# A change to a kernel

A Trainium2 kernel in raw Bass. Each change is traced through the code before it is run; then its result is given, and at the end why.

## The inputs

From the reference program:

~~~python
kernel_name = 'mk_decoder_postln_d1_seqx_r8_1a380c'
~~~

The reference program's inputs, by name, type and shape:

~~~text
x: float32 [2, 256, 512]
ctx_4096: float32 [2, 512, 512]
L0_attn_in_proj_w: float32 [18560, 512]
L0_attn_conv_w: float32 [10240, 1, 4]
L0_attn_conv_b: float32 [10240]
L0_attn_dt_bias: float32 [128]
L0_attn_D: float32 [128]
L0_attn_norm_w: float32 [8192]
L0_attn_out_proj_w: float32 [512, 8192]
L0_xattn_Wq_w: float32 [512, 512]
L0_xattn_Wq_b: float32 [512]
L0_xattn_Wk_w: float32 [512, 512]
L0_xattn_Wk_b: float32 [512]
L0_xattn_fn_w: float32 [512]
L0_xattn_qn_w: float32 [512]
L0_xattn_kn_w: float32 [512]
L0_ffn_qweight_gu: uint32 [64, 2752]
L0_ffn_qzeros_gu: uint32 [4, 344]
L0_ffn_scales_gu: float32 [4, 2752]
L0_ffn_g_idx_gu: int32 [512]
L0_ffn_qweight_down: uint32 [172, 512]
L0_ffn_qzeros_down: uint32 [10, 64]
L0_ffn_scales_down: float32 [10, 512]
L0_ffn_g_idx_down: int32 [1376]
~~~

## The kernel

This version passes the check below. Parts that the changes do not touch are left out, as marked.

~~~python
from contextlib import ExitStack
import numpy as np
import concourse.bass as bass
from concourse import mybir
ALU = mybir.AluOpType
ACT = mybir.ActivationFunctionType
F32 = mybir.dt.float32
F32R = mybir.dt.float32r
BF16 = mybir.dt.bfloat16
P = 128
BATCH, SEQ, HID = 2, 256, 512
TOK = BATCH * SEQ
KT = HID // P
TT = TOK // P
HEADS, HEAD_DIM, STATE, GROUPS, TAPS = 128, 64, 128, 8, 4
# ... lines 16 to 18 left out
BLK = 3 * P
# ... lines 20 to 24 left out
CHUNKS = [(c, min(c + 512, 2 * FF)) for c in range(0, 2 * FF, 512)]
FTILES = [(HID * b + k, min(P, (FF - HID * b) // KT)) for b in range(3) for k in range(KT)]
LN_EPS, GATE_EPS, RMS_EPS = 1e-5, 1e-5, 1e-6
def reach(eng, sem, value):
    if not (isinstance(value, int) and value <= 0):
        eng.wait_ge(sem, value)
def split_product(nc, out, w_hi, w_lo, x_hi, x_lo, first, last, extra=False):
    pairs = ((w_hi, x_hi), (w_hi, x_lo), (w_lo, x_hi))
    for n, (w, x) in enumerate(pairs):
# ... lines 34 to 36 left out
def mamba(nc, ctx, dram, out_acc, feat, k_t, ident, neg_half):
    sem = lambda name: ctx.enter_context(nc.semaphore(name))
# ... lines 39 to 55 left out
    ld_w = [sem("ld_w0"), sem("ld_w1")]
    ld_rows = [sem(f"ld_rows{q}") for q in range(4)]
    with ExitStack() as part:
        sb = lambda name, shape, dt=F32: part.enter_context(nc.sbuf_tensor(name, shape, dt))
        xt = sb("xt", [P, KT, TOK])
        d_row = sb("d_row", [P, HEADS])
# ... lines 62 to 69 left out
        dexp = sb("dexp", [P, TOK])
        dln = sb("dln", [P, TOK])
        dpos = sb("dpos", [P, TOK])
        dt_h = sb("dt_h", [P, TOK])
        cs = sb("cs", [P, TOK])
        dsum, da, rest1, rest2 = dpos, dabs, dexp, dln
        tables = {"gu": (4, 2 * FF, 86), "dn": (10, HID, P)}
        flat, flat_rest, flat3, packed, nibbles, zeros = {}, {}, {}, {}, {}, {}
        for m, (groups, cols, parts) in tables.items():
            n = groups * cols // P
            flat[m] = sb(f"flat_{m}", [P, n])
            flat_rest[m] = sb(f"flat_rest_{m}", [P, 2, n])
            flat3[m] = sb(f"flat3_{m}", [P, 3, n], BF16)
            words = groups * cols // PACK // parts
            packed[m] = sb(f"packed_{m}", [parts, words], mybir.dt.uint32)
            nibbles[m] = sb(f"nibbles_{m}", [parts, PACK * words], mybir.dt.uint32)
            zeros[m] = sb(f"zeros_{m}", [parts, PACK * words], BF16)
        ld_tab, tab_s, tab_out = sem("ld_tab"), {m: sem(f"tab_{m}") for m in tables}, sem("tab_out")
        wk = sb("wk", [P, KT, HID])
        rows = sb("k_rows", [P, 3, HID])
        neg_half8 = sb("neg_half8", [P, 8])
        ssf, msf, rf = sb("ssf", [P, 8]), sb("msf", [P, 8]), sb("rf", [P, 8])
        ssk, msk, rk = sb("ssk", [P, 8]), sb("msk", [P, 8]), sb("rk", [P, 8])
        fn = sb("fn", [P, 2, HID])
        src_t = sb("src_t", [P, 2, KT, P])
        kb = sb("kb", [P, 2, HID])
        scratch = sb("scratch", [P, HID], BF16)
        mov6 = sb("mov6", [P, 6, TOK], BF16)
        sta6 = sb("sta6", [P, 6, TOK], BF16)
        pre = sb("pre", [P, 2, TOK])
        v = sb("v", [P, 2, TOK])
        th = sb("th", [P, 2, TOK])
        bc = sb("bc", [P, 2, 2, TOK])
        ld_const, ld_out, ld_dt = sem("ld_const"), sem("ld_out"), sem("ld_dt")
        ld_x = [sem(f"ld_x{kt}") for kt in range(KT)]
        ld_side = [sem("ld_side_b"), sem("ld_side_c")]
        x_hi_s, x_lo_s, dt_split, dt_mm, small = [sem(n) for n in "x_hi_s x_lo_s dt_split dt_mm small_s".split()]
        side_hi, side_lo, side_mm = sem("side_hi"), sem("side_lo"), sem("side_mm")
# ... lines 108 to 114 stand in the diff
        consts = ((neg_half8, "neg_half8"), (neg_a, "neg_a"), (dt_bias, "dt_bias"), (ident, "ident"), (conv_w, "conv_w"),
                  (conv_b, "conv_b"), (mask, "mask"), (norm_w, "norm_w"),
                  (ones_row, "ones_row"), (neg_half, "neg_half"), (ones2, "ones2"))
        all_consts = 16 * (len(consts) + 1)
        def over_groups(eng, step):
            step(0, 0)
            step(1, 1)
            with eng.Fori(2, GROUPS - 2, 2) as g:
                step(g, 0)
                step(g + 1, 1)
            step(GROUPS - 2, 0)
            step(GROUPS - 1, 1)
        with nc.Block() as block:
            @block.sync
            def _(sp):
# ... lines 130 to 135 stand in the diff
                        reach(sp, side_lo, 2 * g + s - 1)
# ... lines 137 to 150 stand in the diff
                    sp.wait_ge(tab_s[m], 5 + PACK + 1)
                    for r in range(3):
                        sp.dma_start(dram[f"scale3_{m}"][r].rearrange("(p n) -> p n", p=P), flat3[m][:, r, :])\
                            .then_inc(tab_out, 16)
                    sp.dma_start(dram[f"zero_{m}"].rearrange("(p n) -> p n", p=zeros[m].shape[0]), zeros[m][:])\
                        .then_inc(tab_out, 16)
                for n in range(2):
                    sp.dma_start(raw_main[:, n, :], dram["w_main"][n]).then_inc(ld_w[n], 16)
                sp.wait_ge(dt_dve, 14)
                sp.dma_start(dram["mov_rows"], mov6[:]).then_inc(rows_out, 16)
                sp.dma_start(dram["sta_rows"], sta6[:]).then_inc(rows_out, 16)
                sp.wait_ge(rows_out, 32)
                for q in range(4):
                    for dst, src in ((mov, "mov_rows"), (sta, "sta_rows")):
                        sp.dma_start(dst[32 * q:32 * q + 6, :, :],
                                     dram[src][4 * q:4 * q + 4].rearrange("h r t -> r h t")).then_inc(ld_rows[q], 16)
                sp.wait_ge(ld_out, 16)
                sp.wait_ge(tab_out, 16 * 8)
            @block.tensor
            def _(pe):
                def project(bank, k):
                    for kt in range(KT):
                        ks = slice(kt * P, kt * P + P)
                        ins = split_product(nc, banks[bank][:], w_hi[:, k, ks], w_lo[:, k, ks], x_hi[:, kt, :],
                                            x_lo[:, kt, :], kt == 0, kt == KT - 1)
                    return ins
                def scores(g, buf):
                    reach(pe, bc_s, 2 * g + 2)
                    reach(pe, cb_s, 2 * g)
                    for b in range(BATCH):
                        o = b * SEQ
                        nc.tensor.matmul(banks[2 + b][:, 0:SEQ], bc[:, buf, 0, o:o + P], bc[:, buf, 1, o:o + SEQ],
                                         start=True, stop=True)
                        nc.tensor.matmul(banks[2 + b][:, SEQ:BLK], bc[:, buf, 0, o + P:o + SEQ],
                                         bc[:, buf, 1, o + P:o + SEQ], start=True, stop=True).then_inc(cb_mm, 1)
                def transpose_features(buf):
                    for kt in range(KT):
                        ins = nc.tensor.transpose(banks[5][:, kt * P:kt * P + P], fn[:, buf, kt * P:kt * P + P],
                                                  ident[:])
                    ins.then_inc(k_tr, 1)
                def keys(g, buf):
                    reach(pe, k_src, g + 1)
                    reach(pe, k_b, g)
                    for kt in range(KT):
                        ins = nc.tensor.matmul(banks[6][:], src_t[:, buf, kt, :], wk[:, kt, :], start=(kt == 0),
                                               stop=(kt == KT - 1))
                    ins.then_inc(k_mm, 1)
                def transpose_keys(g, buf):
                    reach(pe, k_n, g + 1)
                    reach(pe, k_out, g)
                    for kt in range(KT):
                        ins = nc.tensor.transpose(banks[7][:, kt * P:kt * P + P], kb[:, buf, kt * P:kt * P + P],
                                                  ident[:])
                    ins.then_inc(k_tr2, 1)
                pe.wait_ge(dt_split, 2)
                for kt in range(KT):
                    pe.wait_ge(x_lo_s, kt + 1)
                    ks = slice(kt * P, kt * P + P)
                    ins = split_product(nc, banks[4][:], w_hi[:, 2, ks], w_lo[:, 2, ks], x_hi[:, kt, :],
                                        x_lo[:, kt, :], kt == 0, kt == KT - 1)
                ins.then_inc(dt_mm, 1)
                def step(g, buf):
                    for s in range(2):
                        reach(pe, side_hi, 2 * g + s + 1)
                        reach(pe, side_lo, 2 * g + s + 1)
                        reach(pe, pre_s, 2 * g + s - 1)
                        project(s, s).then_inc(side_mm, 1)
                        if s == 0 and not (isinstance(g, int) and g <= 1):
                            transpose_keys(g - 2, buf)
                    if isinstance(g, int) and g == 0:
                        pe.wait_ge(ld_const, all_consts)
                        pe.wait_ge(dt_dve, 3)
                        for t in range(TT):
                            nc.tensor.transpose(banks[4][:, t * P:t * P + P], dt_h[:, t * P:t * P + P], ident[:])\
                                .then_inc(dt_tr, 1)
                        pe.wait_ge(ld_wk, 64)
                    reach(pe, f_n, g + 1)
                    reach(pe, k_src, g)
                    transpose_features(buf)
                    if not (isinstance(g, int) and g == 0):
                        scores(g - 1, 1 - buf)
                    keys(g, buf)
                over_groups(pe, step)
                transpose_keys(GROUPS - 2, 0)
                scores(GROUPS - 1, 1)
# ... lines 236 to 244 stand in the diff
                    act.wait_ge(ld_x[kt], 16)
                    nc.scalar.activation(x_hi[:, kt, :], xt[:, kt, :], ACT.Copy).then_inc(x_hi_s, 1)
                def halve(g, s):
                    reach(act, ld_side[s], 16 * g + 16)
                    reach(act, side_mm, 2 * g + s - 1)
                    nc.scalar.activation(w_hi[:, s, :], raw[:, s, :], ACT.Copy).then_inc(side_hi, 1)
                def take_scores(g):
                    for b in range(BATCH):
                        reach(act, cb_mm, 2 * g + b + 1)
                        nc.scalar.activation(cb[:, bass.ds(g, 1), b, :].rearrange("p a n -> p (a n)"),
                                             banks[2 + b][:, 0:BLK], ACT.Copy).then_inc(cb_s, 1)
                halve(0, 0)
                halve(0, 1)
                act.wait_ge(ld_const, all_consts)
                act.wait_ge(dt_mm, 1)
                nc.scalar.activation(dabs[:], banks[4][:], ACT.Abs, bias=dt_bias[:]).then_inc(dt_act, 1)
                act.wait_ge(dt_act, 1)
# ... lines 262 to 273 stand in the diff
                                         ACT.Copy).then_inc(k_out, 1)
                def square_keys(g, buf):
                    reach(act, k_b, g + 1)
                    act.wait_ge(f_sq, 8)
                    reach(act, k_sq, g)
                    nc.scalar.activation(scratch[:], kb[:, buf, :], ACT.Square, accum_out=ssk[:, bass.ds(g, 1)])\
                        .then_inc(k_sq, 1)
                def step(g, buf):
                    m = 2 * g
                    for s in range(2):
                        reach(act, side_mm, m + s + 1)
                        reach(act, v_s, 8 * g - 1 + s)
                        nc.scalar.activation(pre[:, s, :], banks[s][:], ACT.Copy).then_inc(pre_s, 1)
                        if not (isinstance(g, int) and g == GROUPS - 1):
                            halve(g + 1, s)
                        if s == 0 and not (isinstance(g, int) and g == 0):
                            square_keys(g - 1, 1 - buf)
# ... lines 291 to 297 stand in the diff
                    def tanh(s):
                        reach(act, v_s, 8 * g + 7 + s)
                        reach(act, bc_s, m + s - 1)
                        nc.scalar.activation(th[:, s, :], v[:, s, :], ACT.Tanh).then_inc(th_s, 1)
                    reach(act, k_tr, g + 1)
                    reach(act, k_mm, g - 1)
                    nc.scalar.activation(src_t[:, buf].rearrange("p a b -> p (a b)"), banks[5][:], ACT.Copy)\
# ... lines 305 to 310 stand in the diff
                square_keys(GROUPS - 1, 1)
                take_keys(GROUPS - 2)
                take_scores(GROUPS - 1)
                take_keys(GROUPS - 1)
            @block.vector
            def _(dve):
                dve.wait_ge(dt_split, 1)
                nc.vector.tensor_tensor(w_lo[:, 2, :], raw[:, 2, :], w_hi[:, 2, :].bitcast(F32), ALU.subtract)\
                    .then_inc(dt_split, 1)
                for kt in range(KT):
                    dve.wait_ge(x_hi_s, kt + 1)
                    nc.vector.tensor_tensor(x_lo[:, kt, :], xt[:, kt, :], x_hi[:, kt, :].bitcast(F32),
                                            ALU.subtract).then_inc(x_lo_s, 1)
                def halve(g, s):
                    reach(dve, ld_side[s], 16 * g + 16)
                    reach(dve, side_hi, 2 * g + s + 1)
                    reach(dve, side_mm, 2 * g + s - 1)
                    nc.vector.tensor_tensor(w_lo[:, s, :], raw[:, s, :], w_hi[:, s, :].bitcast(F32), ALU.subtract)\
                        .then_inc(side_lo, 1)
                halve(0, 0)
                halve(0, 1)
                dve.wait_ge(ld_const, all_consts)
                nc.vector.tensor_scalar(conv_w[:], conv_w[:], 0.5, None, ALU.mult).then_inc(small, 1)
                nc.vector.tensor_scalar(conv_b[:], conv_b[:], 0.5, None, ALU.mult).then_inc(small, 1)
                nc.vector.tensor_copy(d_col[0:64, :], d_row[0:64, 0:HEADS:2]).then_inc(small, 1)
                nc.vector.tensor_copy(d_col[64:P, :], d_row[64:P, 1:HEADS:2]).then_inc(small, 1)
                nc.vector.tensor_copy(ident16[:], ident[:]).then_inc(small, 1)
                for half in range(2):
                    nc.vector.tensor_copy(mask16[:, half, :], mask[:]).then_inc(small, 1)
                dve.wait_ge(small, 7)
                dve.wait_ge(dt_act, 1)
                nc.vector.tensor_scalar(dpos[:], banks[4][:], dt_bias[:], 0.0, ALU.add, ALU.max).then_inc(dt_dve, 1)
                dve.wait_ge(dt_act, 3)
                dve.wait_ge(dt_dve, 1)
                nc.vector.tensor_tensor(dsum[:], dpos[:], dln[:], ALU.add).then_inc(dt_dve, 1)
                dve.wait_ge(dt_dve, 2)
                nc.vector.tensor_scalar(dt_h[:], dsum[:], 0.001, 100.0, ALU.max, ALU.min).then_inc(dt_dve, 1)
                def split_table(m):
                    done, f, rest, parts = tab_s[m], flat[m], flat_rest[m], flat3[m]
                    nc.vector.tensor_copy(parts[:, 0, :], f[:]).then_inc(done, 1)
                    dve.wait_ge(done, 1)
                    nc.vector.tensor_tensor(rest[:, 0, :], f[:], parts[:, 0, :], ALU.subtract).then_inc(done, 1)
                    dve.wait_ge(done, 2)
                    nc.vector.tensor_copy(parts[:, 1, :], rest[:, 0, :]).then_inc(done, 1)
                    dve.wait_ge(done, 3)
                    nc.vector.tensor_tensor(rest[:, 1, :], rest[:, 0, :], parts[:, 1, :], ALU.subtract)\
                        .then_inc(done, 1)
                    dve.wait_ge(done, 4)
                    nc.vector.tensor_copy(parts[:, 2, :], rest[:, 1, :]).then_inc(done, 1)
                    for r in range(PACK):
                        nc.vector.tensor_scalar(nibbles[m][:, r::PACK], packed[m][:], 4 * r, 15,
# ... lines 362 to 370 stand in the diff
                    nc.vector.scalar_tensor_tensor(out=fn[:, buf, :],
                                                   in0=feat[:, bass.ds(g, 1), :].rearrange("p a n -> p (a n)"),
                                                   scalar=rf[:, bass.ds(g, 1)], in1=rows[:, 0, :], op0=ALU.mult,
                                                   op1=ALU.mult).then_inc(f_n, 1)
                def bias_keys(g, buf):
                    reach(dve, k_mm, g + 1)
                    reach(dve, k_tr2, g - 1)
                    reach(dve, k_n, g - 1)
                    nc.vector.tensor_tensor(kb[:, buf, :], banks[6][:], rows[:, 2, :], ALU.add).then_inc(k_b, 1)
                def mean_keys(g):
                    reach(dve, k_sq, g + 1)
                    nc.vector.tensor_scalar(msk[:, bass.ds(g, 1)], ssk[:, bass.ds(g, 1)], 1.0 / HID, RMS_EPS,
                                            ALU.mult, ALU.add).then_inc(k_ms, 1)
                def scale_keys(g, buf):
                    reach(dve, k_b, g + 1)
                    reach(dve, k_rs, g + 1)
                    nc.vector.scalar_tensor_tensor(out=kb[:, buf, :], in0=kb[:, buf, :], scalar=rk[:, bass.ds(g, 1)],
                                                   in1=rows[:, 1, :], op0=ALU.mult, op1=ALU.mult).then_inc(k_n, 1)
                def step(g, buf):
                    m = 2 * g
                    after_first = not (isinstance(g, int) and g == 0)
                    before_last = not (isinstance(g, int) and g == GROUPS - 1)
                    if after_first:
                        bias_keys(g - 1, 1 - buf)
                    for s in range(2):
                        col = TILES + GROUPS * s + g
                        reach(dve, pre_s, m + s + 1)
                        reach(dve, th_s, m + s - 1)
                        reach(dve, bc_s, m + s - 1)
                        w = conv_w[:, bass.ds(col, 1), TAPS - 1:TAPS].rearrange("p a b -> p (a b)")
                        nc.vector.tensor_scalar(v[:, s, :], pre[:, s, :], w, conv_b[:, bass.ds(col, 1)], ALU.mult,
# ... lines 402 to 407 stand in the diff
                            conv_tap(nc, k, v[:, s, :], pre[:, s, :], conv_w, TILES + GROUPS * s + g)\
                                .then_inc(v_s, 1)
                    if before_last:
                        halve(g + 1, 1)
                    if after_first:
# ... lines 413 to 427 stand in the diff
                    for s in range(2):
                        reach(dve, th_s, m + s + 1)
                        nc.vector.scalar_tensor_tensor(out=bc[:, buf, s, :], in0=th[:, s, :], scalar=1.0,
                                                       in1=v[:, s, :], op0=ALU.add, op1=ALU.mult).then_inc(bc_s, 1)
                def decay():
                    dve.wait_ge(ones_set, 2)
                    dve.wait_ge(dt_dve, 3)
                    nc.vector.tensor_scalar(da[:], dt_h[:], neg_a[:], None, ALU.mult).then_inc(dt_dve, 1)
                    dve.wait_ge(dt_dve, 4)
                    for b in range(BATCH):
                        o = b * SEQ
                        nc.vector.tensor_tensor_scan(cs[:, o:o + SEQ], ones_row[:], da[:, o:o + SEQ], 0.0,
                                                     ALU.mult, ALU.add).then_inc(dt_dve, 1)
                    dve.wait_ge(dt_dve, 6)
                    nc.vector.tensor_copy(mov6[:, 0, :], cs[:]).then_inc(dt_dve, 1)
                    dve.wait_ge(dt_dve, 7)
                    nc.vector.tensor_tensor(rest1[:], cs[:], mov6[:, 0, :], ALU.subtract).then_inc(dt_dve, 1)
                    dve.wait_ge(dt_dve, 8)
                    nc.vector.tensor_copy(mov6[:, 2, :], rest1[:]).then_inc(dt_dve, 1)
                    dve.wait_ge(dt_dve, 9)
                    nc.vector.tensor_tensor(rest2[:], rest1[:], mov6[:, 2, :], ALU.subtract).then_inc(dt_dve, 1)
                    dve.wait_ge(dt_dve, 10)
                    nc.vector.tensor_copy(mov6[:, 4, :], rest2[:]).then_inc(dt_dve, 1)
                    dve.wait_ge(dt_dve, 11)
                    for r in range(3):
                        nc.vector.tensor_scalar(sta6[:, 2 * r + 1, :], mov6[:, 2 * r, :], -1.0, None, ALU.mult)\
                            .then_inc(dt_dve, 1)
                over_groups(dve, step)
                bias_keys(GROUPS - 1, 1)
                mean_keys(GROUPS - 1)
                scale_keys(GROUPS - 1, 1)
            @block.gpsimd
            def _(pool):
# ... lines 461 to 468 stand in the diff
                        .then_inc(k_rs, 1)
                def step(g, buf):
                    if not (isinstance(g, int) and g == 0):
                        root(g - 1)
                    reach(pool, f_n, g + 1)
                    nc.gpsimd.tensor_copy(feat[:, bass.ds(g, 1), :].rearrange("p a n -> p (a n)"), fn[:, buf, :])\
                        .then_inc(f_keep, 1)
                over_groups(pool, step)
                root(GROUPS - 1)
    with ExitStack() as part:
        main_loop(nc, ctx, part, dram, out_acc, dict(
            x_hi=x_hi, x_lo=x_lo, ident=ident, ident16=ident16, mask16=mask16, ones2=ones2, neg_half=neg_half,
            conv_w=conv_w, conv_b=conv_b, norm_w=norm_w, d_col=d_col, dt_tok=dt_tok, cb=cb, banks=banks,
            raw=raw_main, mov=mov, sta=sta, ld_w=ld_w, ld_rows=ld_rows))
    keep.close()
def conv_tap(nc, k, v, pre, conv_w, col):
    v3 = v.rearrange("p (b t) -> p b t", b=BATCH)
    p3 = pre.rearrange("p (b t) -> p b t", b=BATCH)
    w = conv_w[:, bass.ds(col, 1), TAPS - 1 - k:TAPS - k].rearrange("p a b -> p (a b)")
    return nc.vector.scalar_tensor_tensor(out=v3[:, :, k:], in0=p3[:, :, 0:SEQ - k], scalar=w, in1=v3[:, :, k:],
                                          op0=ALU.mult, op1=ALU.add)
def main_loop(nc, ctx, part, dram, out_acc, t):
    sb = lambda name, shape, dt=F32: part.enter_context(nc.sbuf_tensor(name, shape, dt))
    sem = lambda name: ctx.enter_context(nc.semaphore(name))
    x_hi, x_lo, ident, ident16, mask16 = t["x_hi"], t["x_lo"], t["ident"], t["ident16"], t["mask16"]
    conv_w, conv_b, norm_w, d_col, dt_tok, cb = (t["conv_w"], t["conv_b"], t["norm_w"], t["d_col"], t["dt_tok"],
                                                 t["cb"])
    banks = t["banks"]
    acc, bank_in, bank_seg, bank_y = banks[0:4], banks[4], banks[5:7], banks[7]
    raw, mov, sta, ld_w, ld_rows = t["raw"], t["mov"], t["sta"], t["ld_w"], t["ld_rows"]
    w_hi = sb("m_w_hi", [P, 2, 2 * HID], F32R)
    w_lo = sb("m_w_lo", [P, 2, 2 * HID], F32R)
    raw_o = sb("m_raw_o", [P, 2, HID])
    o_hi = sb("m_o_hi", [P, 2, HID], F32R)
    o_lo = sb("m_o_lo", [P, 2, HID], F32R)
    gate_th = sb("m_gate_th", [P, 2, TOK])
    gate = sb("m_gate", [P, 4, TOK])
    pre = sb("m_pre", [P, 2, TOK])
# ... lines 507 to 522 left out
    S = {n: sem("s_" + n) for n in names}
    ld_o = [sem("ld_o0"), sem("ld_o1")]
# ... lines 525 to 536 left out
    with nc.Block() as block:
        @block.sync
        def _(sp):
# ... lines 540 to 551 left out
            def load_rows(g, q):
                reach(sp, S["seg"], 4 * (8 * (g - 1) + 2 * q + 2))
                for dst, src in ((mov, "mov_rows"), (sta, "sta_rows")):
                    sp.dma_start(dst[32 * q:32 * q + 6, :, :],
# ... lines 556 to 571 left out
        def _(pe):
            def project(half, buf):
                for kt in range(KT):
                    ks = slice(half * HID + kt * P, half * HID + kt * P + P)
# ... lines 576 to 595 left out
            def scan(g, j):
# ... lines 597 to 602 left out
                for b in range(BATCH):
                    for s in range(2):
                        for h in range(2):
                            lo = 0 if s == 0 else SEQ
                            ins = nc.tensor.matmul(
                                bank_y[64 * h:64 * h + 64, b * SEQ + s * P:(b + 1) * SEQ],
                                x_tok[:, j % 2, 2 * b + s, 64 * h:64 * h + 64],
                                sc[:, j % 2, 2 * h + b, lo:lo + SEQ - s * P],
                                start=(s == 0), stop=(s == 1), skip_group_check=True)
                ins.then_inc(S["y_mm"], 1)
            def out_project(g, j, tts):
# ... lines 614 to 619 left out
                for tt in tts:
                    if j == 0:
                        reach(pe, S["acc_out"], 4 * g + tt + 1)
                    ts = slice(tt * P, tt * P + P)
# ... lines 624 to 627 left out
            def step(g, j, A, T, U, O):
                p = 8 * g + j
                if A:
# ... lines 631 to 633 left out
                    if isinstance(p, int) and p == 1:
# ... lines 635 to 671 left out
        def _(act):
# ... lines 673 to 689 left out
            def step(g, j, A, T, U, O):
# ... lines 691 to 730 left out
                if A and not (isinstance(g, int) and g == GROUPS - 1 and j >= 6):
# ... lines 732 to 734 left out
        def _(dve):
# ... lines 736 to 742 left out
            def scores(g, j, u, halves=(0, 1)):
# ... lines 744 to 749 left out
                for s in halves:
                    lo, hi = ((0, SEQ), (SEQ, BLK))[s]
                    ins = nc.vector.scalar_tensor_tensor(
                        out=sc[:, j % 2, u, lo:hi], in0=ex[:, u, lo:hi],
                        scalar=dt_tok[:, 2 * b + s, bass.ds(16 * g + 2 * j + h, 1)],
                        in1=cb[:, bass.ds(g, 1), b, lo:hi].rearrange("p a n -> p (a n)"), op0=ALU.mult, op1=ALU.mult)
# ... lines 756 to 758 left out
            def silu(n, j):
# ... lines 760 to 762 left out
                nc.vector.scalar_tensor_tensor(out=xs[:, j % 4, :], in0=th[:, j % 2, :], scalar=1.0,
                                               in1=v[:, j % 2, :], op0=ALU.add, op1=ALU.mult)\
                    .then_inc(S["x_silu"], 1)
            def take_sums(g):
# ... lines 767 to 769 left out
                nc.vector.tensor_scalar(ms[:], bank_y[:, 0:2 * TT:2], 1.0 / (INTER // GROUPS), 4 * GATE_EPS,
                                        ALU.mult, ALU.add).then_inc(S["ms"], 1)
            def add_group(g, tts):
                reach(dve, S["rstd"], g + 2)
                reach(dve, S["o_mm"], 8 * g + 8)
                for tt in tts:
                    reach(dve, S["acc_out"], 4 * g + tt + 1)
                    nc.vector.scalar_tensor_tensor(out=out_acc[:, tt, :], in0=acc[tt][:],
                                                   scalar=rstd[:, tt:tt + 1], in1=out_acc[:, tt, :],
                                                   op0=ALU.mult, op1=ALU.add).then_inc(S["acc_out"], 1)
            def step(g, j, A, T, U, O):
                p = 8 * g + j
                og, oj = lag(g, j, 4)
                closing = oj == 7 and not (isinstance(og, int) and og < 0)
# ... lines 784 to 786 left out
                if A and not (isinstance(g, int) and g == GROUPS - 1 and j == 7):
# ... lines 788 to 790 left out
                if A:
                    reach(dve, S["gate_th"], p + 1)
                    reach(dve, S["y_g"], p - 3)
                    nc.vector.scalar_tensor_tensor(out=gate[:, j % 4, :], in0=gate_th[:, j % 2, :], scalar=1.0,
                                                   in1=bank_in[:], op0=ALU.add, op1=ALU.mult)\
# ... lines 796 to 800 left out
                if U:
# ... lines 802 to 805 left out
                    nc.vector.scalar_tensor_tensor(out=y1[:], in0=xs[:, uj % 4, :], scalar=d_col[:, bass.ds(n, 1)],
                                                   in1=bank_y[:], op0=ALU.mult, op1=ALU.add).then_inc(S["y_a"], 1)
# ... lines 808 to 811 left out
                if U:
# ... lines 813 to 815 left out
                    nc.vector.tensor_tensor(yg[:, uj % 2, :], y1[:], gate[:, uj % 4, :], ALU.mult)\
# ... lines 817 to 819 left out
                    nc.vector.scalar_tensor_tensor(out=y_lo[:, uj % 2, :], in0=yg[:, uj % 2, :],
                                                   scalar=norm_w[:, bass.ds(n, 1)],
                                                   in1=y_hi[:, uj % 2, :].bitcast(F32), op0=ALU.mult,
# ... lines 823 to 843 left out
        def _(pool):
            def step(g, j, A, T, U, O):
                og, oj = lag(g, j, 4)
                if oj == 7 and not (isinstance(og, int) and og < 0):
                    root(og)
                if U:
# ... lines 850 to 856 left out
                    if uj == 1:
                        reach(pool, S["ss_mm"], ug)
                        nc.gpsimd.tensor_tensor(sqa[:], sq[:, 0, :], sq[:, 1, :], ALU.add).then_inc(S["sq_sum"], 2)
                    elif uj >= 2:
                        reach(pool, S["sq_sum"], n)
                        nc.gpsimd.tensor_tensor(sqa[:], sqa[:], sq[:, uj % 2, :], ALU.add).then_inc(S["sq_sum"], 1)
            def root(g):
# ... lines 864 to 866 left out
                nc.gpsimd.tensor_tensor(rstd[:], ms[:], t["neg_half"][:], ALU.pow).then_inc(S["rstd"], 1)
# ... lines 868 to 870 left out
def normalize_rows(nc, S, dve, x, tt, stats, mv, var, mean_done):
# ... lines 872 to 875 left out
    nc.vector.tensor_scalar(var[:, tt:tt + 1], mv[:, tt, 1:2], LN_EPS, None, ALU.add).then_inc(S["ln"], 1)
def twice(rows):
    return rows.unsqueeze(1).broadcast_to([rows.shape[0], 2, rows.shape[1]])
def one_hot(nc, dve, done, idx_i, idx_f, wrap, hot, group, groups):
    nc.vector.tensor_copy(idx_f, idx_i).then_inc(done, 1)
    dve.wait_ge(done, 1)
    nc.vector.tensor_scalar(wrap, idx_f, 0.0, float(groups), ALU.is_lt, ALU.mult).then_inc(done, 1)
    dve.wait_ge(done, 2)
    nc.vector.tensor_tensor(wrap, idx_f, wrap, ALU.add).then_inc(done, 1)
# ... lines 885 to 888 left out
def attention(nc, ctx, dram, x, feat, k_t, ident, neg_half, keep):
    sem = lambda name: ctx.enter_context(nc.semaphore(name))
    with ExitStack() as part:
        sb = lambda name, shape, dt=F32: part.enter_context(nc.sbuf_tensor("a_" + name, shape, dt))
        banks = [part.enter_context(nc.psum_tensor(f"a_bank{i}", [P, 512], F32)) for i in range(8)]
# ... lines 894 to 896 left out
        rows = sb("rows", [P, 2, HID])
# ... lines 898 to 929 left out
        S = {n: sem("a_" + n) for n in names}
        HALF = CHUNKS[1][1]
        ld_q = [sem("a_ld_q0"), sem("a_ld_q1")]
        items = [(c, kt) for c in range(len(CHUNKS)) for kt in range(KT)]
        UNPACKS = len(items) // (TT + 2)
        with nc.Block() as block:
            @block.sync
            def _(sp):
                sp.dma_start(gi, dram["gi_gu"].partition_broadcast(12)).then_inc(S["ldi"], 16)
# ... lines 939 to 943 left out
                for r, name in enumerate(("qn_w", "bq")):
                    sp.dma_start(rows[:, r, :], dram[name].partition_broadcast(P)).then_inc(S["ldc"], 16)
                sp.dma_start(wq[:], dram["wq_t"]).then_inc(S["ldw"], 16)
                for half, cols in enumerate((slice(0, HALF), slice(HALF, 2 * FF))):
# ... lines 948 to 951 left out
            def _(pe):
# ... lines 953 to 992 left out
                def attend(t):
# ... lines 994 to 996 left out
                    for kt in range(KT):
                        ins = nc.tensor.matmul(bank_row[:], ex_t[:, t % 2, kt, :], feat[:, 4 * (t // 2) + kt, :],
                                               start=(kt == 0), stop=(kt == KT - 1))
                    ins.then_inc(S["att"], 1)
                def gather(i):
                    c, kt = items[i]
                    lo, hi = CHUNKS[c]
                    reach(pe, S["dq_w"], i - 1)
                    nc.tensor.matmul(bank_scale[i % 2][:, 0:hi - lo], hot[:, kt:HID:KT], sc_gu[:, lo:hi],
                                     start=True, stop=True).then_inc(S["gs"], 1)
                    nc.tensor.matmul(bank_zero[i % 2][:, 0:hi - lo], hot[0:4, kt:HID:KT], z_gu[:, lo:hi],
# ... lines 1008 to 1029 left out
            def _(act):
# ... lines 1031 to 1055 left out
                def high(i):
                    c, kt = items[i]
                    lo, hi = CHUNKS[c]
                    act.wait_ge(S["dq_w"], i + 1)
                    nc.scalar.activation(gu_hi[:, kt, lo:hi], w_gu[:, i % 2, 0:hi - lo], ACT.Copy)\
# ... lines 1061 to 1077 left out
            def _(dve):
# ... lines 1079 to 1084 left out
                nc.vector.tensor_scalar(var[:], mv[:, :, 1], LN_EPS, None, ALU.add).then_inc(S["ln"], 1)
                dve.wait_ge(S["rln"], 1)
                for t in range(TT):
                    nc.vector.tensor_scalar(x[:, t, :], x[:, t, :], mv[:, t, 0:1], rln[:, t:t + 1],
                                            ALU.subtract, ALU.mult).then_inc(S["x1"], 1)
                dve.wait_ge(S["ldi"], 32)
                one_hot(nc, dve, S["hot"], gi, gf, wrap, hot[:], group[:], 4)
                def bias(t):
                    dve.wait_ge(S["proj"], t + 1)
                    reach(dve, S["tr_q"], t - 1)
                    nc.vector.tensor_tensor(qb[:, t % 2, :], bank_row[:], rows[:, 1, :], ALU.add)\
                        .then_inc(S["qb"], 1)
                def mean_square(t):
                    dve.wait_ge(S["ssq"], t + 1)
                    nc.vector.tensor_scalar(msq[:, t:t + 1], ssq[:, t:t + 1], 1.0 / HID, RMS_EPS, ALU.mult,
                                            ALU.add).then_inc(S["msq"], 1)
                def scale(t):
                    dve.wait_ge(S["rq"], t + 1)
                    nc.vector.scalar_tensor_tensor(out=qb[:, t % 2, :], in0=qb[:, t % 2, :], scalar=rq[:, t:t + 1],
                                                   in1=rows[:, 0, :], op0=ALU.mult, op1=ALU.mult)\
                        .then_inc(S["qn"], 1)
                def maximum(t):
# ... lines 1107 to 1110 left out
                    nc.vector.tensor_scalar(nmax[:, t:t + 1], smax[:, t:t + 1], -float(HID) ** -0.5, None,
                                            ALU.mult).then_inc(S["nmax"], 1)
                def add_attention(t):
# ... lines 1114 to 1118 left out
                    nc.vector.scalar_tensor_tensor(out=x[:, t, :], in0=bank_row[:], scalar=rsum[:, t:t + 1],
                                                   in1=x[:, t, :], op0=ALU.mult, op1=ALU.add)\
# ... lines 1121 to 1123 left out
                def normalize(t):
                    dve.wait_ge(S["rln"], t + 2)
                    nc.vector.tensor_scalar(x[:, t, :], x[:, t, :], mv[:, t, 0:1], rln[:, t:t + 1],
                                            ALU.subtract, ALU.mult).then_inc(S["y"], 1)
                def unpack(i):
                    c, kt = items[i]
                    lo, hi = CHUNKS[c]
                    w = hi - lo
                    dve.wait_ge(ld_q[hi > HALF], 32)
                    reach(dve, S["dq_dif"], i)
                    nc.vector.tensor_scalar(nib[:, 0:w], q_gu[:, lo:hi], shifts[:, kt:kt + 1], 15,
# ... lines 1135 to 1143 left out
                    nc.vector.tensor_tensor(w_gu[:, i % 2, 0:w], dif[:, 0:w], bank_scale[i % 2][:, 0:w], ALU.mult)\
# ... lines 1145 to 1165 left out
            def _(pool):
                def low(i):
                    c, kt = items[i]
                    lo, hi = CHUNKS[c]
                    pool.wait_ge(S["dq_hi"], i + 1)
                    nc.gpsimd.tensor_tensor(gu_lo[:, kt, lo:hi], w_gu[:, i % 2, 0:hi - lo],
                                            gu_hi[:, kt, lo:hi].bitcast(F32), ALU.subtract)\
                        .then_inc(S["dq_lo"], 1)
                def root_variance(t):
                    pool.wait_ge(S["ln"], 2 * TT + 1 + 3 * (t + 1))
                    nc.gpsimd.tensor_tensor(rln[:, t:t + 1], var[:, t:t + 1], neg_half[:, 0:1], ALU.pow)\
                        .then_inc(S["rln"], 1)
                pool.wait_ge(S["ln"], 2 * TT + 1)
                nc.gpsimd.tensor_tensor(rln[:], var[:], neg_half[:], ALU.pow).then_inc(S["rln"], 1)
                pool.wait_ge(S["x1"], TT)
                for s in range(TT + 2):
# ... lines 1182 to 1184 left out
                    if s < TT:
                        pool.wait_ge(S["msq"], s + 1)
                        nc.gpsimd.tensor_tensor(rq[:, s:s + 1], msq[:, s:s + 1], neg_half[:, 0:1], ALU.pow)\
# ... lines 1188 to 1192 left out
def feed_forward(nc, ctx, dram, x, feat, k_t, ident, neg_half, keep):
    sem = lambda name: ctx.enter_context(nc.semaphore(name))
    gu_hi, gu_lo = keep["gu_hi"], keep["gu_lo"]
    NF = len(FTILES)
    with ExitStack() as part:
        sb = lambda name, shape, dt=F32: part.enter_context(nc.sbuf_tensor("f_" + name, shape, dt))
        banks = [part.enter_context(nc.psum_tensor(f"f_bank{i}", [P, 512], F32)) for i in range(8)]
# ... lines 1200 to 1206 left out
        gate_th, gate, h, w_dn = (feat[:, 2 * n:2 * n + 2, :] for n in range(4))
# ... lines 1208 to 1223 left out
        S = {n: sem("f_" + n) for n in names}
        def columns(t, base, f):
            lo, m = FTILES[f]
            return t[..., base + lo:base + lo + KT * (m - 1) + 1:KT]
        with nc.Block() as block:
            @block.sync
            def _(sp):
                sp.dma_start(gi, dram["gi_dn"].partition_broadcast(30)).then_inc(S["ldi"], 16)
# ... lines 1232 to 1246 left out
            def _(pe):
# ... lines 1248 to 1264 left out
                def down(f):
# ... lines 1266 to 1268 left out
                    for tt in range(TT):
                        rows = slice(tt * P, tt * P + P)
                        ins = split_product(nc, out_bank[tt][:], h_hi[0:m, b, rows], h_lo[0:m, b, rows],
# ... lines 1272 to 1294 left out
            def _(act):
# ... lines 1296 to 1298 left out
                for f, (_, m) in enumerate(FTILES):
# ... lines 1300 to 1310 left out
            def _(dve):
# ... lines 1312 to 1318 left out
                for f, (_, m) in enumerate(FTILES):
# ... lines 1320 to 1322 left out
                    nc.vector.scalar_tensor_tensor(out=gate[0:m, b, :], in0=gate_th[0:m, b, :], scalar=1.0,
                                                   in1=bank_gate[0:m, :], op0=ALU.add, op1=ALU.mult)\
# ... lines 1325 to 1336 left out
                    nc.vector.tensor_tensor(w_dn[0:m, b, :], dif[0:m, :], bank_scale[0:m, :], ALU.mult)\
# ... lines 1338 to 1342 left out
                    nc.vector.scalar_tensor_tensor(out=h[0:m, b, :], in0=gate[0:m, b, :], scalar=0.5,
                                                   in1=bank_up[0:m, :], op0=ALU.mult, op1=ALU.mult)\
                        .then_inc(S["h"], 1)
                def normalize(tt):
                    dve.wait_ge(S["rln"], tt + 1)
                    nc.vector.tensor_scalar(x[:, tt, :], x[:, tt, :], mv[:, tt, 0:1], rln[:, tt:tt + 1],
                                            ALU.subtract, ALU.mult).then_inc(S["y"], 1)
                for tt in range(TT):
                    dve.wait_ge(S["dn"], tt + 1)
                    nc.vector.tensor_tensor(x[:, tt, :], out_bank[tt][:], x[:, tt, :], ALU.add).then_inc(S["xo"], 1)
# ... lines 1353 to 1358 left out
            def _(pool):
                for f, (_, m) in enumerate(FTILES):
# ... lines 1361 to 1367 left out
                for tt in range(TT):
                    pool.wait_ge(S["ln"], 3 * tt + 3)
                    nc.gpsimd.tensor_tensor(rln[:, tt:tt + 1], var[:, tt:tt + 1], neg_half[:, 0:1], ALU.pow)\
                        .then_inc(S["rln"], 1)
def build(nc, dram):
    with ExitStack() as ctx:
        x = ctx.enter_context(nc.sbuf_tensor("x_rows", [P, TT, HID], F32))
        feat = ctx.enter_context(nc.sbuf_tensor("feat", [P, 8, HID], F32))
        k_t = ctx.enter_context(nc.sbuf_tensor("k_t", [P, KT, 8 * P], F32))
        ident = ctx.enter_context(nc.sbuf_tensor("ident", [P, P], F32))
        neg_half = ctx.enter_context(nc.sbuf_tensor("neg_half", [P, TT], F32))
        mamba(nc, ctx, dram, x, feat, k_t, ident, neg_half)
        keep = {name: ctx.enter_context(nc.sbuf_tensor(name, [P, KT, 2 * FF], F32R)) for name in ("gu_hi", "gu_lo")}
        attention(nc, ctx, dram, x, feat, k_t, ident, neg_half, keep)
        feed_forward(nc, ctx, dram, x, feat, k_t, ident, neg_half, keep)
def layouts(inputs):
# ... lines 1384 to 1397 left out
    a["D"] = f("L0_attn_D").reshape(HEADS)
# ... lines 1399 to 1404 left out
    a["ctx_tok"] = ctx.transpose(1, 0, 2)
    for name, key in (("wk_t", "Wk_w"), ("wq_t", "Wq_w")):
        a[name] = f("L0_xattn_" + key).T.reshape(KT, P, HID).transpose(1, 0, 2)
    for name, key in (("fn_w", "fn_w"), ("kn_w", "kn_w"), ("qn_w", "qn_w"), ("bk", "Wk_b"), ("bq", "Wq_b")):
# ... lines 1409 to 1418 left out
    a["neg_half8"] = np.full((P, 8), -0.5, np.float32)
# ... lines 1420 to 1425 left out
    arrays, dram = {}, {}
    for name, a in layouts(inputs).items():
        arrays[f"in_{name}"] = a
        dram[name] = nc.dram_tensor(f"in_{name}", a.shape, mybir.dt.from_np(a.dtype), kind="ExternalInput").ap()
# ... lines 1430 to 1438 left out
~~~

## The check

Each version is built for the chip and then run in the instruction-level simulator with its race detector on. The run must end, and the outputs must be finite and agree with the reference within bounds. A version can fail by a data race, a semaphore race, a deadlock, NaN or inf, wrong values, a read of memory that it has not written, or a refusal by the build. The simulator fills memory that was never written with NaN and refuses most reads of bytes that still belong to an earlier tile.

## Change 1, to the kernel above

~~~diff
--- before.py
+++ after.py
@@ -108,7 +108,8 @@
         dt_act, dt_dve, dt_tr, rows_out = sem("dt_act"), sem("dt_dve"), sem("dt_tr"), sem("rows_out")
         pre_s, v_s, th_s, bc_s, cb_mm, cb_s = (sem("side_pre"), sem("side_v"), sem("side_th"), sem("side_bc"),
                                                sem("cb_mm"), sem("cb_s"))
-        ld_feat, ld_wk, ones_set = sem("ld_feat"), sem("ld_wk"), sem("ones_set")
+        ld_feat = [sem("ld_feat0"), sem("ld_feat1")]
+        ld_wk, ones_set = sem("ld_wk"), sem("ones_set")
         f_sq, f_ms, f_rs, f_n, f_keep = sem("f_sq"), sem("f_ms"), sem("f_rs"), sem("f_n"), sem("f_keep")
         k_tr, k_src, k_mm, k_b, k_sq, k_ms, k_rs, k_n, k_tr2, k_out = [sem("k_" + n) for n in (
             "tr src mm b sq ms rs n tr2 out").split()]
@@ -130,6 +131,10 @@
                 sp.dma_start(raw[:, 2, :], dram["w_side"][2 * GROUPS]).then_inc(ld_dt, 16)
                 for kt in range(KT):
                     sp.dma_start(xt[:, kt, :], dram["xt"][:, kt, :]).then_inc(ld_x[kt], 16)
+                def constants():
+                    for dst, name in consts:
+                        sp.dma_start(dst[:], dram[name]).then_inc(ld_const, 16)
+                    sp.dma_start(d_row[:], dram["D"].partition_broadcast(P)).then_inc(ld_const, 16)
                 def step(g, _):
                     for s in range(2):
                         reach(sp, side_hi, 2 * g + s - 1)
@@ -137,14 +142,16 @@
                         src = dram["w_side"][bass.ds(2 * g + s, 1)].rearrange("a p n -> p (a n)")
                         sp.dma_start(raw[:, s, :], src).then_inc(ld_side[s], 16)
                     if isinstance(g, int) and g == 0:
+                        constants()
+                        sp.dma_start(feat[:, 0:2, :], dram["ctx_tok"][:, 0:2, :]).then_inc(ld_feat[0], 16)
+                    if isinstance(g, int) and g == 1:
+                        sp.dma_start(wk[:], dram["wk_t"]).then_inc(ld_wk, 16)
+                        for n, name in enumerate(("fn_w", "kn_w", "bk")):
+                            sp.dma_start(rows[:, n, :], dram[name].partition_broadcast(P)).then_inc(ld_wk, 16)
+                        sp.dma_start(feat[:, 2:8, :], dram["ctx_tok"][:, 2:8, :]).then_inc(ld_feat[1], 16)
                         for m in tables:
                             sp.dma_start(flat[m][:], dram[f"sc_{m}"]).then_inc(ld_tab, 16)
                             sp.dma_start(packed[m][:], dram[f"qz_{m}"]).then_inc(ld_tab, 16)
-                        sp.dma_start(feat[:], dram["ctx_tok"]).then_inc(ld_feat, 16)
-                        sp.dma_start(wk[:], dram["wk_t"]).then_inc(ld_wk, 16)
-                        for n, name in enumerate(("fn_w", "kn_w", "bk")):
-                            sp.dma_start(rows[:, n, :], dram[name].partition_broadcast(P)).then_inc(ld_wk, 16)
-                    if isinstance(g, int) and g == 1:
                         sp.dma_start(out_acc[:], dram["x_tok"]).then_inc(ld_out, 16)
                 over_groups(sp, step)
                 for m in tables:
@@ -236,9 +243,6 @@
                 transpose_keys(GROUPS - 1, 1)
             @block.scalar
             def _(act):
-                for dst, name in consts:
-                    act.dma_start(dst[:], dram[name]).then_inc(ld_const, 16)
-                act.dma_start(d_row[:], dram["D"].partition_broadcast(P)).then_inc(ld_const, 16)
                 act.wait_ge(ld_dt, 16)
                 nc.scalar.activation(w_hi[:, 2, :], raw[:, 2, :], ACT.Copy).then_inc(dt_split, 1)
                 for kt in range(KT):
@@ -262,12 +266,13 @@
                 nc.scalar.activation(dexp[:], dabs[:], ACT.Exp, scale=-1.0).then_inc(dt_act, 1)
                 act.wait_ge(dt_act, 2)
                 nc.scalar.activation(dln[:], dexp[:], ACT.Ln, bias=1.0).then_inc(dt_act, 1)
-                def square_features():
-                    act.wait_ge(ld_feat, 16)
-                    for n in range(8):
+                def square_features(part, tiles):
+                    act.wait_ge(ld_feat[part], 16)
+                    for n in range(*tiles):
                         reach(act, f_sq, n)
                         nc.scalar.activation(scratch[:], feat[:, n, :], ACT.Square, accum_out=ssf[:, n:n + 1])\
                             .then_inc(f_sq, 1)
+                square_features(0, (0, 2))
                 def take_keys(g):
                     reach(act, k_tr2, g + 1)
                     nc.scalar.activation(k_t[:, :, bass.ds(g * P, P)], banks[7][:].rearrange("p (a b) -> p a b", a=KT),
@@ -291,7 +296,6 @@
                     if not (isinstance(g, int) and g <= 1):
                         take_keys(g - 2)
                     if isinstance(g, int) and g == 0:
-                        square_features()
                         act.wait_ge(dt_tr, TT)
                         nc.scalar.activation(dt_tok[:].rearrange("p a b -> p (a b)"), banks[4][:], ACT.Copy)\
                             .then_inc(dt_act, 1)
@@ -305,6 +309,8 @@
                         .then_inc(k_src, 1)
                     tanh(0)
                     tanh(1)
+                    if isinstance(g, int) and g == 0:
+                        square_features(1, (2, 8))
                     if not (isinstance(g, int) and g == 0):
                         take_scores(g - 1)
                 over_groups(act, step)
@@ -362,9 +368,10 @@
                                                 ALU.logical_shift_right, ALU.bitwise_and).then_inc(done, 1)
                     dve.wait_ge(done, 5 + PACK)
                     nc.vector.tensor_scalar(zeros[m][:], nibbles[m][:], 1.0, None, ALU.add).then_inc(done, 1)
-                def mean_features():
-                    dve.wait_ge(f_sq, 8)
-                    nc.vector.tensor_scalar(msf[:], ssf[:], 1.0 / HID, RMS_EPS, ALU.mult, ALU.add).then_inc(f_ms, 1)
+                def mean_features(lo, hi):
+                    dve.wait_ge(f_sq, hi)
+                    nc.vector.tensor_scalar(msf[:, lo:hi], ssf[:, lo:hi], 1.0 / HID, RMS_EPS, ALU.mult, ALU.add)\
+                        .then_inc(f_ms, 1)
                 def normalize_features(g, buf):
                     reach(dve, k_tr, g - 1)
                     reach(dve, f_keep, g - 1)
@@ -402,6 +409,8 @@
                                                 ALU.add).then_inc(v_s, 1)
                         if before_last and s == 0:
                             halve(g + 1, 0)
+                        if s == 0 and not after_first:
+                            mean_features(0, 2)
                     for k in range(1, TAPS):
                         for s in range(2):
                             dve.wait_ge(v_s, 8 * g + 2 * k + s - 1)
@@ -413,15 +422,16 @@
                         mean_keys(g - 1)
                         scale_keys(g - 1, 1 - buf)
                     else:
-                        mean_features()
                         dve.wait_ge(f_rs, 1)
                         dve.wait_ge(ld_wk, 64)
                         normalize_features(0, 0)
                         decay()
                     if isinstance(g, int) and g == 1:
+                        mean_features(2, 8)
                         dve.wait_ge(ld_tab, 64)
                         for which in tables:
                             split_table(which)
+                        dve.wait_ge(f_rs, 2)
                     if before_last:
                         normalize_features(g + 1, 1 - buf)
                     reach(dve, cb_mm, 2 * (g - 1))
@@ -461,8 +471,10 @@
                 nc.gpsimd.memset(mov6[:], 1.0).then_inc(ones_set, 1)
                 nc.gpsimd.memset(sta6[:], 1.0).then_inc(ones_set, 1)
                 pool.wait_ge(ld_const, all_consts)
-                pool.wait_ge(f_ms, 1)
-                nc.gpsimd.tensor_tensor(rf[:], msf[:], neg_half8[:], ALU.pow).then_inc(f_rs, 1)
+                for n, tiles in enumerate((slice(0, 2), slice(2, 8))):
+                    pool.wait_ge(f_ms, n + 1)
+                    nc.gpsimd.tensor_tensor(rf[:, tiles], msf[:, tiles], neg_half8[:, tiles], ALU.pow)\
+                        .then_inc(f_rs, 1)
                 def root(g):
                     reach(pool, k_ms, g + 1)
                     nc.gpsimd.tensor_tensor(rk[:, bass.ds(g, 1)], msk[:, bass.ds(g, 1)], neg_half8[:, 0:1], ALU.pow)\
~~~

### Trace

1. The diff, hunk by hunk.
 - Semaphores: `ld_feat` becomes a list of two; `ld_wk` and `ones_set` keep their names.
 - sync, first part: a new `constants()` issues the 11 `consts` loads plus `d_row`, on `ld_const`.
 - sync `step`: at g = 0 it issues `constants()` and `feat[:, 0:2, :]` on `ld_feat[0]`. At g = 1 it issues `wk`, three `rows`, `feat[:, 2:8, :]` on `ld_feat[1]`, the tables, then `out_acc`.
 - scalar: the constant DMAs are removed. `square_features(part, tiles)` runs (0, 2) before the steps and (2, 8) at the end of step 0.
 - vector: `mean_features(lo, hi)` runs (0, 2) inside step 0 after `halve(1, 0)`, and (2, 8) in step 1 under `g == 1`, followed by a new `f_rs` 2 wait after `split_table`.
 - gpsimd: the single `rf` power becomes two, over columns 0:2 and 2:8, each behind `f_ms` n + 1, both before `step` is first called.

2. `ld_const` count. `all_consts` = 16 * (11 + 1) = 192. `constants()` issues 11 + 1 DMAs of 16 each, 192 again. No wait went with the removed block on the scalar queue. Could the later issue starve anything? sync step 0 has only waits at values -1 and 0, which `reach` skips, so the constants go out with no dependency. Scalar `halve(0, 0)` and `halve(0, 1)` need only `ld_side`, whose loads are issued just before. Closed.

3. `ld_wk` moved to sync step 1. sync there waits `side_hi` and `side_lo` at 1, then at 2. Those come from `halve(0, 0)` and `halve(0, 1)` on scalar and vector, both issued before those engines wait on `ld_const`. PE's `pe.wait_ge(ld_wk, 64)` in step 0 and vector's `dve.wait_ge(ld_wk, 64)` are therefore reachable: 4 DMAs of 16 make 64. PE's `project` calls of step 0 need only `side_hi`/`side_lo` 1 and 2. No cycle here.

4. `feat` halves. Tiles 0 and 1 arrive under `ld_feat[0]`, tiles 2 to 7 under `ld_feat[1]`. Each semaphore gets one DMA, so 16 means that all of that DMA has landed, as the Trainium skill's DMA page says of the full increment. Does any reader touch tile 2 early? Scalar's second call waits `ld_feat[1]`. Vector step 0 calls `normalize_features(0, 0)` and `normalize_features(1, 1)`, so only tiles 0 and 1 and `rf` columns 0 and 1. Those columns are in the first power, covered by `dve.wait_ge(f_rs, 1)`. Pool's write-back `feat[:, g]` covers tile 0 first, disjoint from the 2:8 DMA. Clean.

5. Step 0 chain. Scalar squares tiles 0 and 1 (`f_sq` = 2) before its steps. Vector step 0: `pre_s` 1, the first `v`, `halve(1, 0)`, then `mean_features(0, 2)` waits `f_sq` 2 and gives `f_ms` = 1. Pool passes `f_ms` 1 and writes `rf[:, 0:2]`, `f_rs` = 1. Vector then passes `f_rs` 1, does `normalize_features(0, 0)` (`f_n` = 1), `decay()` and `normalize_features(1, 1)` (`f_n` = 2). `halve(1, 0)` needs `ld_side[0]` 32, which sync step 1 supplies, and `side_hi` 3 from scalar. Step 0 runs on.

6. Second square pass. Scalar at the end of step 0 waits `ld_feat[1]` 16; sync step 1 issues it after the waits of step 3. `f_sq` reaches 8 before scalar's step 1, so `square_keys(0, ...)` passes its `act.wait_ge(f_sq, 8)` and `scratch` is not shared at that moment.

7. Pool's loop. `for n, tiles in enumerate((slice(0, 2), slice(2, 8)))` waits `f_ms` 1, then `f_ms` 2, and only after it comes `over_groups(pool, step)`. So pool cannot issue `step(0)` (the `f_keep` copy) or `step(1)` (which begins with `root(0)`) until `f_ms` is 2. Who brings `f_ms` to 2? Only `mean_features`, whose second call is in vector's step 1. Does vector reach it without pool?

8. Vector step 1 in code order: `bias_keys(0, 0)` (needs `k_mm` 1, from PE `keys(0, 0)`, which has `wk`, `k_src` 1 and its inputs: reachable). Then the two `v` passes with `halve(2, 0)`, the taps, `halve(2, 1)`. Then, `after_first` being true, the branch that ends `mean_keys(g - 1)` and `scale_keys(g - 1, 1 - buf)`. Only after that branch comes `if isinstance(g, int) and g == 1: mean_features(2, 8)`.

9. `mean_keys(0)` waits `k_sq` 1, from scalar `square_keys(0, 0)` in step 1: reachable. `scale_keys(0, 0)` runs `reach(dve, k_rs, g + 1)` with g = 0, an integer value of 1, so it is a real wait. `k_rs` is incremented by pool's `root`, whose first call is `root(0)` at the start of pool `step(1)`. No other printed line increments it.

10. The cycle: vector sits at `k_rs` 1 inside `scale_keys(0, 0)`; pool sits at `f_ms` 2 before its steps; `f_ms` 2 is issued by vector later in the same program. Vector's stream is in order, so `mean_features(2, 8)` cannot run ahead of the wait. Could the before version have had this? There, pool had one `f_ms` wait, met in vector's step 0, so pool went on to `root(0)`. The split of that wait closed the cycle. It has no timing term: it holds on every schedule.

11. Remaining places. `dve.wait_ge(f_rs, 2)` after `split_table` would be met by the second power, but vector never gets there. `rf[:, 2:8]`, `msf[:, 2:8]` and `neg_half8[:, 2:8]` are [P, 6] SBUF operands, legal for gpsimd, with no PSUM involved. No buffer grew; one semaphore was added. Some lines of pool's prologue and of vector's step are not printed, but the printed order of `scale_keys` before `mean_features(2, 8)` and of the pool loop before `over_groups` decides it.

12. Weighing: no race or unwritten read shows before the stall, since tiles 0 and 1 and columns 0:2 are fully ordered in step 0. The certain fault is the wait cycle between vector (`k_rs` 1) and pool (`f_ms` 2) in group 1. The forecast is that the run stops with engines waiting on each other.

Verdict before the run: it deadlocks (chance of passing: 3 in 100).

### Result

The version deadlocked.

~~~text
DeadlockException: Deadlock detected!
simulate(): machine quiescent with 21 timeline(s) still parked — deadlock:
  core 0 I-1001: parked on SemWait { wait: SyncWait { sync_type: semaphore, id: 152, ant_name: Some("k_rs"), wait_mode: sem_ge_imm, wait_value: Some(1), wait_reg: None }, receive_overhead_ns: 7 }
  core 0 I-1462: parked on SemWait { wait: SyncWait { sync_type: semaphore, id: 142, ant_name: Some("f_ms"), wait_mode: sem_ge_imm, wait_value: Some(2), wait_reg: None }, receive_overhead_ns: 35 }
[cut]
~~~

## Trying a fix

Step 10 found it: I-1001 waits for `k_rs` 1, vector's wait in `scale_keys(0, 0)`; I-1462 waits for `f_ms` 2, pool's second power. The message is cut after these two. Vector must issue `mean_features(2, 8)` before `scale_keys`, which keeps pool's printed order.

~~~diff
--- before.py
+++ after.py
@@ -419,4 +419,6 @@
                     if before_last:
                         halve(g + 1, 1)
+                    if isinstance(g, int) and g == 1:
+                        mean_features(2, 8)
                     if after_first:
                         mean_keys(g - 1)
@@ -428,5 +430,4 @@
                         decay()
                     if isinstance(g, int) and g == 1:
-                        mean_features(2, 8)
                         dve.wait_ge(ld_tab, 64)
                         for which in tables:
~~~

Vector's earlier call needs only `f_sq` 8, which scalar gives at the end of step 0 once `ld_feat[1]` has landed; neither needs vector's keys of step 1. Pool then passes `f_ms` 2 and reaches `root(0)`, so `k_rs` comes to 1. Counts and buffers stay the same, and `f_rs` 2 still guards `normalize_features(2, 0)`. The remaining risk is a race or a left-out wait that the stall hid; it looks small. Chance of passing: 91 in 100.

The patched version passed the check.

The pass confirms that the reordering ends the stall and that no second fault showed; the patched version was not run on a chip. It cures the fault. "Vector must issue" holds only while pool's order stays: pool's second power placed after `root(0)` would also do. The earlier wait for `f_sq` 8 adds no new dependency to the keys: `mean_keys(0)` awaits `k_sq` 1, which scalar gives in `square_keys(0, 0)` only after its own wait for `f_sq` 8.

## Why change 1 failed

The order of the waits is in the code, and one engine's wait blocks its later instructions. In the original kernel pool's prologue waited for a single `f_ms` increment, met in vector's step 0, which protected the `scale_keys` line. A chip would hang too (not run); the Trainium skill's hang page lists an unsatisfiable set of semaphore waits as a cause.

The trace in hindsight. The forecast was right, and steps 7 to 10, which decided it, hold. Recounted: `ld_const` 16 * 12 = 192, `ld_wk` 4 * 16 = 64, `halve(1, 0)` needing `side_hi` 3, and sync step 1 waiting at 1 and 2 all agree. One clause is false: step 11 says that some lines of pool's prologue and of vector's step are not printed, but no lines are marked as left out there, so both streams can be read whole. The verdict did not rest on that clause. The deadlock does not settle all the races that steps 4 and 6 closed in the failing version, since pool's write-back of `feat` never ran there; the patched version's pass supports them in the simulator only.

To carry over. When a wait that stood once in an engine's prologue is split into parts that all stay in the prologue, check that the producer reaches the last part's increment before it waits, directly or through another engine, on anything that the engine issues after that prologue.
